# A change to a kernel

A Trainium2 kernel in raw Bass. Each change is traced through the code before it is run; then its result is given, and at the end why.

## The inputs

The reference program's inputs, by name, type and shape:

~~~text
x: float32 [16, 128, 1024]
ctx_4096: float32 [16, 128, 1024]
g_xattn: float32 [2]
g_ffn: float32 [2]
L0_xattn_Wq: float32 [1024, 1024]
L0_xattn_bq: float32 [1024]
L0_xattn_Wk: float32 [1024, 1024]
L0_xattn_bk: float32 [1024]
L0_xattn_Wv: float32 [1024, 1024]
L0_xattn_bv: float32 [1024]
L0_xattn_interference: float32 [16, 4, 4]
L0_xattn_amp: float32 [1]
L0_xattn_Wo: float32 [1024, 1024]
L0_xattn_bo: float32 [1024]
L0_ffn_W: float32 [1024, 1024]
L0_ffn_bias: float32 [1024]
L0_ffn_A: float32 [16, 16, 1024]
L0_ffn_Bf: float32 [16, 1024, 16]
L0_ffn_coeffs: float32 [16]
L0_ffn_scales: float32 [16]
L1_xattn_Wq: float32 [128, 128]
L1_xattn_bq: float32 [128]
L1_xattn_Wk: float32 [128, 128]
L1_xattn_bk: float32 [128]
L1_xattn_Wv: float32 [128, 128]
L1_xattn_bv: float32 [128]
L1_xattn_Wo: float32 [128, 128]
L1_xattn_bo: float32 [128]
L1_ffn_weight: float32 [1024, 1024]
L1_ffn_bias: float32 [1024]
L1_ffn_centroids: float32 [64, 1024]
L1_ffn_assignments: int32 [1024]
~~~

## The kernel

This version passes the check below. Parts that the changes do not touch are left out, as marked.

~~~python
from contextlib import ExitStack
import numpy as np
import concourse.bass as bass
from concourse import mybir
F32 = mybir.dt.float32
F32R = mybir.dt.float32r
BF16 = mybir.dt.bfloat16
I32 = mybir.dt.int32
ALU = mybir.AluOpType
ACT = mybir.ActivationFunctionType
X = mybir.AxisListType.X
P = 128
B = 16
D = 1024
NC = D // P
TOK = B * P
M = 4
HD = 16
HP = 32
UH = 8
NU = D // (UH * HD)
WIN, PADL = 16, 8
TSTEP = P - WIN
NT1 = 9
NCL = 64
QS = 0.25
RAW = 4
START = 32
def done(t):
    return t + START + 1
def free(t, depth=2):
    return t + START + 1 - depth
def t_range(i):
    if i == 0:
        return 0, PADL + TSTEP, 0
    t0 = PADL + TSTEP * i
    return t0, TSTEP if i < NT1 - 1 else D - t0, t0 - PADL
# ... lines 38 to 49 left out
def scope(nc, ctx):
    def sb(name, shape, dt=F32):
        return ctx.enter_context(nc.sbuf_tensor(name, shape, dt))
    def ps(name, shape, dt=F32):
        return ctx.enter_context(nc.psum_tensor(name, shape, dt))
    def sem(name):
        ctx.sems.append(nc.alloc_semaphore(name=name))
        return ctx.sems[-1]
    return sb, ps, sem
def begin(eng, *sems):
    for s in sems:
        eng.sem_inc(s, START)
def one_ahead(eng, turns, first, second, started=False):
# ... lines 63 to 73 left out
        sb, ps, sem = scope(nc, ctx)
# ... lines 75 to 83 left out
        unit = sb("unit", [P, D])
# ... lines 85 to 138 left out
    def __init__(self, nc, ctx, e, name, src, scale=1.0, share=None, raw=None):
        sb, ps, sem = scope(nc, ctx)
        self.e, self.src, self.scale = e, src, scale
# ... lines 142 to 173 left out
        at = (slice(None), slice(4 * h, 4 * h + 4), bass.ts(RAW * i + k, P))
# ... lines 175 to 199 left out
        sb, ps, sem = scope(nc, ctx)
        self.src, self.lowrank, self.raw, self.a, self.bt = src, lowrank, raw, a, bt
# ... lines 202 to 212 left out
        for dst, src in ((self.ce[:, 0, :], co), (self.ce[:, 1, :], sc),
                         (self.bt, bt.rearrange("(k p) n -> p k n", p=P)),
                         (self.a, a.rearrange("(k p) n -> p k n", p=P))):
# ... lines 216 to 263 left out
        sb, ps, sem = scope(nc, ctx)
        self.rows = src.rearrange("(o p) c -> o p c", p=P)
# ... lines 266 to 297 left out
        sb, ps, sem = scope(nc, ctx)
# ... lines 299 to 330 left out
    G = B // 2
    with Stage(nc) as ctx:
        sb, ps, sem = scope(nc, ctx)
# ... lines 334 to 338 left out
        tb = ps("q_tb", [P, 4, 512]); qb = ps("q_qb", [P, 4, 512])
        x_in = [sem(f"q_x_in{k}") for k in range(4)]
        normed = sem("q_normed"); turned = sem("q_turned"); xhi = sem("q_xhi"); xlo = sem("q_xlo")
# ... lines 342 to 435 left out
    G = B // 2
    with Stage(nc) as ctx:
        sb, ps, sem = scope(nc, ctx)
# ... lines 439 to 538 left out
def staggered(eng, units, per_loop, stages, between=None, at=0, started=()):
    top = max(lead for lead, _ in stages)
    assert top <= per_loop
    def step(i, s, last):
        for lead, f in stages:
            place = s + lead
            if place < 0 or (last and place >= per_loop) or (s < 0 and f in started):
                continue
            turn = i + 1 if place >= per_loop else i
            f(per_loop * turn + place % per_loop, place % per_loop, turn)
    for s in range(-top, 0):
        if between and s == at:
            between()
        step(0, s, False)
    if between and at == 0:
        between()
    turns = units // per_loop
    with eng.Fori(0, turns - 1) as i:
        for s in range(per_loop):
            step(i, s, False)
    for s in range(per_loop):
        step(turns - 1, s, True)
class Units:
    def __init__(self, layer):
        self.layer = layer
        self.per_batch = NU if layer == 0 else NT1
        self.group = 4 if layer == 0 else 3
        self.per_loop = 16 if layer == 0 else 36
        self.batches = self.per_loop // self.per_batch
        self.groups = self.per_loop // self.group
        self.ahead = self.group + 4
    def rows(self, s):
        return P if self.layer == 0 else t_range(s % NT1)[1]
    def group_rows(self, s):
        first = s - s % self.group
        return max(self.rows(first + j) for j in range(self.group))
    def first(self, s):
        return s % self.per_batch == 0
    def group_first(self, s):
        return s % self.group == 0
    def group_last(self, s):
        return s % self.group == self.group - 1
    def nth_group(self, s, i):
# ... lines 582 to 589 stand in the diff
    G, L, upb = un.group, un.ahead, un.per_batch
    R = UH * G
    E = layer
    D3 = 2 + E
    with Stage(nc) as ctx:
        sb, ps, sem = scope(nc, ctx)
        if layer == 0:
            pairs, length, shifts = 16, P, 1
        else:
            pairs, length, shifts = 4, D, G
# ... lines 600 to 633 stand in the diff
        block = ctx.enter_context(nc.Block())
        def twice(a):
            return a.rearrange("r p x -> (r p) x").unsqueeze(1).to_broadcast([64, 2, a.shape[2]])
        def by_head(bank):
            return bank.rearrange("p b (h x) -> p (b h) x", h=4)
        def place(s):
            if layer == 0:
                return s // 4, slice(4 * (s % 4), 4 * (s % 4) + 4), slice(0, P), slice(0, P)
            t0, m, w0 = t_range(s % NT1)
            return s // NT1, slice(0, 4), slice(t0, t0 + m), slice(w0, w0 + P)
        @block.sync
# ... lines 645 to 652 stand in the diff
                    return
                slot, b = s // 4, un.batches * i + s // NU
                sp.wait_ge(st_done, done(u - 13))
                part = slice(s // 4 % 2 * pairs * P, (s // 4 % 2 + 1) * pairs * P)
                sp.dma_start(qs[:, slot].rearrange("p s t -> p (s t)").bitcast(F32),
                             twice(e.q0[b][:, :, part])).then_inc(qk_in[slot], 16)
                sp.dma_start(ks[:, slot].rearrange("p s t -> p (s t)").bitcast(F32),
                             e.k0[b][:, :, part].rearrange("r j x -> (r j) x")).then_inc(qk_in[slot], 16)
            def load_batch(u, s, i):
                if s % NT1:
                    return
                slot, b = s // NT1, un.batches * i + s // NT1
                sp.wait_ge(st_done, done(u - 28))
                sp.dma_start(qs[:, slot].rearrange("p s t -> p (s t)").bitcast(F32),
                             twice(e.q1[b])).then_inc(qk_in[slot], 16)
                sp.dma_start(ks[:, slot].rearrange("p s t -> p (s t)").bitcast(F32),
                             e.k1[b].rearrange("r j x -> (r j) x")).then_inc(qk_in[slot], 16)
            def load_values(u, s, i):
                if s % upb:
                    return
                slot, b = s // upb % 2, un.batches * i + s // upb
                sp.wait_ge(v_ready, free(b))
                flat = vraw[:, slot]
                if layer == 0:
                    sp.dma_start(flat, e.v0[b]).then_inc(v_in[slot], 16)
                else:
                    rows = e.v1[b]
                    windows = bass.AP(rows.tensor, rows.offset, [[P, P], [TSTEP * P, NT1], [1, P]])
                    sp.dma_start(flat, windows).then_inc(v_in[slot], 16)
            def store(u, s, i):
                slot, b = s // upb % 2, un.batches * i + s // upb
# ... lines 684 to 704 stand in the diff
                w.start(pool)
            def values(b, s, nth):
                pool.wait_ge(v_in[s], 16 * (nth + 1))
# ... lines 708 to 722 stand in the diff
                        w.load(pool, i)
                    for s in range(2):
                        values(2 * i + s, s, i)
# ... lines 726 to 728 left out
            def batch_values(u, s, i):
                if un.first(s):
                    values(un.batches * i + s // upb, s // upb % 2, un.batches // 2 * i + s // upb // 2)
            def mask(u, s, i):
                m = un.rows(s)
                kind = {None: 1, 0: 0, 1: 2}[un.edge(s)]
                pool.wait_ge(expd, done(u))
# ... lines 736 to 742 stand in the diff
            staggered(pool, B * upb, un.per_loop, [(2, mask), (6, batch_values)])
        @block.vector
        def _(dve):
# ... lines 746 to 752 stand in the diff
                m = un.rows(s)
                dve.wait_ge(scored, done(u))
                to = nmax[0:m, s // G % 2, :].rearrange("p (a x) -> p a x", a=2)
                if layer == 0:
                    to = to[:, :, 4 * (s % 4):4 * (s % 4) + 4]
                else:
                    to = to.rearrange("p a (j t) -> p a t j", t=G)[:, :, s % G, :]
                if un.edge(s) is None:
                    dve.tensor_reduce(to, s_bank[0:m].rearrange("p b (h x) -> p b h x", h=4), X, ALU.max,
                                      negate=True).then_inc(maxed, 1)
                    return
                nth = 2 * un.batches * i + 2 * (s // NT1) + un.edge(s)
# ... lines 765 to 794 stand in the diff
                act.wait_ge(valued, free(u, D3))
                act.activation(pt[:, s % D3, :, 0:m], by_head(st_bank[:, 2 * k:2 * k + 2, :])[:, :, 0:m],
                               ACT.Exp).then_inc(expd, 1)
            def shift(u, s, i):
                if not un.group_last(s):
                    return
                g, k, mg = un.nth_group(s, i), s // G % 2, un.group_rows(s)
# ... lines 802 to 808 stand in the diff
                    return
                for tile in range(G):
# ... lines 811 to 829 stand in the diff
                if layer == 0:
                    if s % 4 == 0:
                        pe.wait_ge(qk_in[slot], 32 * (i + 1))
                elif un.first(s):
                    pe.wait_ge(qk_in[slot], 32 * (i + 1))
                pe.wait_ge(maxed, free(u, 1))
                if layer == 1:
                    kind = {None: 1, 0: 0, 1: 2}[un.edge(s)]
                    for bank in range(2):
                        pe.matmul(s_bank[0:m, bank, :], identb[:, 0:m],
                                  band[:, kind, :, :].rearrange("p h t -> p (h t)"), start=True, stop=False,
                                  skip_group_check=True)
                for j in range(4):
                    for half in range(2):
                        at = slice(64 * half, 64 * half + 64)
                        a = pe.matmul(s_bank[0:m, half, j * P:(j + 1) * P], qs[at, slot, js.start + j, q],
                                      ks[at, slot, js.start + j, k], start=layer == 0, stop=True,
                                      skip_group_check=True)
                a.then_inc(scored, 1)
            def turn_max(u, s, i):
                if not un.group_last(s):
# ... lines 851 to 858 stand in the diff
                if un.group_first(s):
                    nth = un.groups // 2 * i + s // G // 2
                    pe.wait_ge(shift_in[s // G % 2], 16 * shifts * (nth + 1))
                pe.wait_ge(expd, free(u))
                for j in range(4):
                    for half in range(2):
                        at = slice(64 * half, 64 * half + 64)
                        a = pe.matmul(st_bank[:, st + half, j * P:j * P + m], ks[at, slot, js.start + j, k],
                                      qs[at, slot, js.start + j, q], start=True, stop=True,
                                      skip_group_check=True)
# ... lines 869 to 898 stand in the diff
    with Stage(nc) as ctx:
        sb, ps, sem = scope(nc, ctx)
        if ln_on:
            ln = Norm(nc, ctx, n + "ln")
        xin = sb(n + "xin", [P, 4, D])
        rows = sb(n + "rows", [P, 4, D])
# ... lines 905 to 907 left out
        tb = ps(n + "tb", [P, 4, 512]); gb = ps(n + "gb", [P, 4, 512])
        bias_in = sem(n + "bias_in"); masked = sem(n + "masked")
        x_in = [sem(n + f"x_in{k}") for k in range(4)]
        ready = sem(n + "ready") if ln_on else None
        turned = sem(n + "turned"); xhi = sem(n + "xhi"); xlo = sem(n + "xlo"); mm = sem(n + "mm")
        based = sem(n + "based"); gated = sem(n + "gated"); summed = sem(n + "res_added")
        out_sem = [sem(n + f"out{k}") for k in range(2)]
        block = ctx.enter_context(nc.Block())
        loads = 1 if ln_on else 2
        halves = lambda a: a.rearrange("p (a b) -> p a b", a=2)
        @block.sync
        def _(sp):
            begin(sp, *out_sem)
            def load(t, s, i):
# ... lines 922 to 928 stand in the diff
                sp.dma_start(dst[t], out[:, s % 2, :]).then_inc(out_sem[s % 2], 16)
            load(0, 0, 0)
            sp.dma_start(biasb[:], bias.partition_broadcast(P)).then_inc(bias_in, 16)
# ... lines 932 to 934 left out
            for k in range(2):
                sp.wait_ge(out_sem[k], 16 * (B // 2) + START)
# ... lines 937 to 941 left out
        def _(dve):
# ... lines 943 to 946 left out
            if mask is not None:
                dve.tensor_tensor(biasb[:], biasb[:], mask, ALU.mult).then_inc(masked, 1)
            if mask is not None:
                dve.wait_ge(masked, 1)
            def normalise(t, s, i):
                k = s % 2
                dve.wait_ge(x_in[s], 16 * loads * (i + 1))
                if ln_on:
                    dve.wait_ge(turned, free(t))
                    ln.run(dve, t, k, xin[:, s, :], rows[:, k, :]).then_inc(ready, 1)
                    dve.wait_ge(ready, done(t))
                dve.scalar_tensor_tensor(xin[:, s, :], biasb[:], gate(t), xin[:, s, :],
                                         ALU.mult, ALU.add).then_inc(based, 1)
            def turned_lo(t, s, i):
# ... lines 961 to 967 stand in the diff
                k = s % 2
                dve.wait_ge(mm, done(t))
                dve.wait_ge(based, t + 1)
                dve.wait_ge(out_sem[k], 16 * (2 * i + s // 2) + START)
                if mask is None:
                    dve.scalar_tensor_tensor(halves(out[:, k, :]), gb[:, 2 * k:2 * k + 2, :], gate(t),
                                             halves(xin[:, s, :]), ALU.mult, ALU.add).then_inc(summed, 1)
                    return
                dve.scalar_tensor_tensor(halves(out[:, k, :]), gb[:, 2 * k:2 * k + 2, :], gate(t),
                                         halves(mask), ALU.mult, ALU.mult).then_inc(gated, 1)
                dve.wait_ge(gated, t + 1)
                dve.tensor_tensor(out[:, k, :], out[:, k, :], xin[:, s, :], ALU.add).then_inc(summed, 1)
            staggered(dve, B, 4, [(2, normalise), (1, turned_lo), (0, output)])
        @block.scalar
        def _(act):
# ... lines 983 to 1005 stand in the diff
                return three_passes(pe, gb[:, 2 * k + h, :], lambda x, c: xt[x][:, k, c, :],
                                    lambda y, c: (w.hi, w.lo)[y][:, c, h * 512:(h + 1) * 512], range(NC))
            def first_half(t, s, i):
                pe.wait_ge(xlo, done(t))
                pe.wait_ge(summed, free(t))
                half(t, s, 0)
# ... lines 1012 to 1021 stand in the diff
        ln1 = Norm(nc, ctx, "fln"); ln2 = Norm(nc, ctx, "pln")
        shared = sb("f0_shared", [P, 8, D])
        w = LowRankWeight(nc, ctx, "f0", e.i["WfT0"], (e.i["A0"], e.i["BfT0"], e.i["coeffs"], e.i["scales"]),
# ... lines 1025 to 1030 left out
        wt = sb("p1_wt", [P, 4, P]); b = sb("p1_b", [P, 4]); bvb = sb("p1_bvb", [P, P])
        xn = sb("p1_xn", [P, 2, D]); cin = sb("p1_cin", [P, 2, D]); vout = sb("p1_v", [P, 2, NC, P])
        banks = ps("f0_banks", [P, 8, 512])
        tb, gb, pb, vb = banks[:, 0:2, :], banks[:, 2:4, :], banks[:, 4:6, :], banks[:, 6:8, :]
        w_in = sem("p1_w_in"); scaled = sem("p1_scaled"); bias_in = sem("f0_bias_in")
        x_in = [sem(f"f0_x_in{k}") for k in range(4)]; c_in = [sem(f"p1_c_in{k}") for k in range(2)]
        ready = sem("f0_ready"); turned = sem("f0_turned"); xhi = sem("f0_xhi"); xlo = sem("f0_xlo")
        mm = sem("f0_mm"); based = sem("f0_based"); summed = sem("f0_res_added")
        normed = sem("p1_normed"); pmm = [sem("p1_qmm"), sem("p1_kmm")]; hi = [sem("p1_qhi"), sem("p1_khi")]
        lo = [sem("p1_qlo"), sem("p1_klo")]; vmm = sem("p1_vmm"); vdone = sem("p1_vdone")
        x_out = [sem(f"f0_x_out{k}") for k in range(2)]; v_out = [sem(f"p1_v_out{k}") for k in range(2)]
        qk_out = [[sem(f"p1_{c}_out{k}") for k in range(2)] for c in "qk"]
        block = ctx.enter_context(nc.Block())
        halves = lambda a: a.rearrange("p (a b) -> p a b", a=2)
# ... lines 1045 to 1168 left out
        def _(pe):
# ... lines 1170 to 1187 left out
            def project(j, other, late):
                def run(t, s, i):
# ... lines 1190 to 1194 left out
                    src = (cin if j else xn)[:, s % 2, :]
# ... lines 1196 to 1212 left out
def select(nc, e, w):
    with Stage(nc) as ctx:
        sb, ps, sem = scope(nc, ctx)
        ln = Norm(nc, ctx, "seln")
# ... lines 1217 to 1233 stand in the diff
        out_sem = [sem(f"se_out{k}") for k in range(2)]
        block = ctx.enter_context(nc.Block())
        halves = lambda a: a.rearrange("p (a b) -> p a b", a=2)
        def batches(eng, stages):
            pairs = [(lead, lambda t, place, i, f=f: f(t, place % 2, place, i)) for lead, f in stages]
            staggered(eng, B, 4, pairs)
        @block.sync
        def _(sp):
            begin(sp, *out_sem)
            for dst, src in ((wt[:], e.i["WT1"][:, 3, :]), (b[:], e.i["b1"]),
                             (cent[:], e.i["centT"].rearrange("(c p) n -> p c n", p=P)),
# ... lines 1245 to 1252 stand in the diff
                sp.wait_ge(summed, done(t))
                sp.dma_start(e.x3[t], x3[:, s, :]).then_inc(out_sem[s], 16)
            batches(sp, [(3, load), (0, store)])
            for k in range(2):
                sp.wait_ge(out_sem[k], 16 * (B // 2) + START)
# ... lines 1258 to 1267 left out
        def _(dve):
# ... lines 1269 to 1290 left out
            def choose(t, s, place, i):
                dve.wait_ge(expd, done(t))
                dve.tensor_reduce(total[:], ex[:, s, :], X, ALU.add).then_inc(small, 1)
                dve.wait_ge(small, 4 * t + 1)
                dve.reciprocal(share[:], total[:]).then_inc(small, 1)
                dve.wait_ge(small, 4 * t + 2)
                dve.tensor_scalar(hits[:], ex[:, s, :], share[:, 0:1], 0.01, ALU.mult, ALU.is_gt).then_inc(small, 1)
# ... lines 1298 to 1301 left out
                dve.tensor_scalar(e.token_gate[:, bass.ds(t, 1)], any_[:], e.gate[:, 3:4], None,
                                  ALU.mult).then_inc(chosen, 1)
            batches(dve, [(3, residual), (1, lowest), (0, choose)])
# ... lines 1305 to 1320 stand in the diff
                act.wait_ge(logit, free(t))
                act.activation(xt[:, s].rearrange("p (a c) t -> p a (c t)", a=2), xb[:], ACT.Copy).then_inc(x_out, 1)
            def exponential(t, s, place, i):
# ... lines 1324 to 1339 stand in the diff
                pe.wait_ge(x_out, free(t, 1))
                for c in range(NC):
                    m = pe.transpose(xb[:, c // 4, c % 4 * P:(c % 4 + 1) * P], xn[:, s, c * P:(c + 1) * P],
                                     e.ident[:])
                m.then_inc(x_turned, 1)
            def logits(t, s, place, i):
                pe.wait_ge(x_out, done(t))
                pe.wait_ge(expd, free(t, 1))
# ... lines 1348 to 1354 stand in the diff
            for h in range(2):
                m = pe.matmul(ob[:, h, :], sel[:], onehot[:, h * 512:(h + 1) * 512], start=True, stop=True)
            m.then_inc(fin_pe, 1)
# ... lines 1358 to 1365 left out
        e.row_mask = scope(nc, ctx)[0]("row_mask", [P, D])
# ... lines 1367 to 1369 left out
def program(nc, ins, out, stages=99):
    e = Env()
    e.i = ins
    dram = lambda name, shape, dt=F32: nc.dram_tensor(name, shape, dt).ap()
    e.q0 = dram("q0", [B, 32, 2, 32 * P]); e.k0 = dram("k0", [B, 32, 4, 32 * P])
    e.v0 = dram("v0", [B, P, D])
# ... lines 1376 to 1382 stand in the diff
        e.gate = sb("gate", [P, 4])
        e.token_gate = sb("token_gate", [P, B])
        e.out = out
        e.bqf = sb("bqf", [P, NC]); e.bkf = sb("bkf", [P, NC]); e.bvf = sb("bvf", [P, D])
# ... lines 1387 to 1389 left out
def layout(x, ctx_4096, g_xattn, g_ffn, L0_xattn_Wq, L0_xattn_bq, L0_xattn_Wk, L0_xattn_bk, L0_xattn_Wv, L0_xattn_bv,
           L0_xattn_interference, L0_xattn_amp, L0_xattn_Wo, L0_xattn_bo, L0_ffn_W, L0_ffn_bias, L0_ffn_A, L0_ffn_Bf,
           L0_ffn_coeffs, L0_ffn_scales, L1_xattn_Wq, L1_xattn_bq, L1_xattn_Wk, L1_xattn_bk, L1_xattn_Wv,
           L1_xattn_bv, L1_xattn_Wo, L1_xattn_bo, L1_ffn_weight, L1_ffn_bias, L1_ffn_centroids,
           L1_ffn_assignments):
    part, free_ = np.arange(P)[:, None], np.arange(P)[None, :]
    h, d, i = part // 64, part // 4 % 16, part % 4
# ... lines 1397 to 1422 stand in the diff
    c = np.ascontiguousarray
    f = np.float32
    return {
# ... lines 1426 to 1432 stand in the diff
        "x": x, "ctx": ctx_4096, "ctxT": c(ctx_4096.reshape(TOK, D).T),
        "Wq0": L0_xattn_Wq, "Wk0": L0_xattn_Wk, "Wv0": L0_xattn_Wv,
        "bq0": col(L0_xattn_bq), "bk0": col(L0_xattn_bk), "bv0": col(L0_xattn_bv),
        "WoT0": c(L0_xattn_Wo.T[heads0]), "bo0": L0_xattn_bo,
        "WfT0": c(L0_ffn_W.T), "bf0": L0_ffn_bias,
# ... lines 1438 to 1444 stand in the diff
    }
def kernel(**inputs):
    import concourse.bacc as bacc
# ... lines 1448 to 1456 left out
~~~

## The check

Each version is built for the chip and then run in the instruction-level simulator with its race detector on. The run must end, and the outputs must be finite and agree with the reference within bounds. A version can fail by a data race, a semaphore race, a deadlock, NaN or inf, wrong values, a read of memory that it has not written, or a refusal by the build. The simulator fills memory that was never written with NaN and refuses most reads of bytes that still belong to an earlier tile. The race detector takes semaphore waits and drains, with what follows from them, as order. Queue order serves between TensorE's matmuls and transposes, except in the row-tile case below; on another engine it does not order a compute instruction's write after an earlier compute instruction's read, whatever the distance. It also counts as data races, when nothing orders them, two engines on one PSUM bank and 32-partition quadrant, reads included; two matmuls from different row tiles of one tiling mode into one bank and quadrant; and two Pool instructions in which different Q7 cores both read or both write the same 16 partitions, the cores being counted from each operand's start partition. A wait on an engine's compute instruction covers its earlier compute instructions. Most reads of SBUF or PSUM bytes last written under another tensor's name are refused, padding included.

## Change 1, to the kernel above

~~~diff
--- before.py
+++ after.py
@@ -582,8 +582,6 @@
         return self.groups * i + s // self.group
     def edge(self, s):
         return {0: 0, NT1 - 1: 1}.get(s % NT1) if self.layer == 1 else None
-    def group_edge(self, s):
-        return {0: 0, NT1 // 3 - 1: 1}.get(s % NT1 // 3) if self.layer == 1 else None
 def attend(nc, e, layer, w=None):
     un = Units(layer)
     n = f"a{layer}_"
@@ -600,34 +598,35 @@
         qs = sb(n + "qs", [P, 4, pairs, length], F32R)
         ks = sb(n + "ks", [P, 4, pairs, length], F32R)
         vraw = sb(n + "vraw", [P, 2, upb * P])
-        vz = sb(n + "vz", [P, 2, 4 * upb, 3 * HD])
-        ones = sb(n + "ones", [P, 3 * HD])
-        nmax = sb(n + "nmax", [P, 2, R])
+        vpad = sb(n + "vpad", [P, 2, UH * upb, HP])
+        nmax = sb(n + "nmax", [P, 2, R], F32R)
         nrow = sb(n + "nrow", [R, 2, P], F32R)
         pt = sb(n + "pt", [P, D3, UH, P])
-        rinv = sb(n + "rinv", [P, 2, P])
-        att = sb(n + "att", [P, 2, D])
+        osb = sb(n + "osb", [P, 2, 2, P])
+        rinv = sb(n + "rinv", [P, 2, UH])
+        att = sb(n + "att", [P, 2, upb * P])
+        stores = 1 if layer == 0 else 3
         mark = sb(n + "mark", [P, 1])
         if layer == 1:
             bandf = sb(n + "bandf", [P, 2, 3, P])
             band = sb(n + "band", [P, 3, 4, P], BF16)
             bandi = sb(n + "bandi", [P, 3, P], I32)
             identb = sb(n + "identb", [P, P], BF16)
-            edges = sb(n + "edges", [P, 2])
+            edges = sb(n + "edges", [P, 2, 2])
             raw = sb(n + "raw", [P, UH])
-            pad_ln = sb(n + "pad_ln", [R, 2, P])
-            pad_sel = sb(n + "pad_sel", [R, 4, 2 * HD])
-            pad_in = sb(n + "pad_in", [R, 2, P])
-            pad_exp = sb(n + "pad_exp", [R, 2, P])
+            low = sb(n + "low", [P, 2, UH])
+            epad = sb(n + "epad", [P, 2, UH])
+            den = sb(n + "den", [P, UH])
         s_bank = ps(n + "s_bank", [P, 2, 512]); st_bank = ps(n + "st_bank", [P, 4, 512])
-        n_bank = ps(n + "n_bank", [P, 1, 512]); o_bank = ps(n + "o_bank", [P, 1, 512])
+        b_bank = ps(n + "b_bank", [P, 1, 512]); o_bank = ps(n + "o_bank", [P, 1, 512])
         zeroed = sem(n + "zeroed"); const = sem(n + "const")
         qk_in = [sem(n + f"qk_in{k}") for k in range(4)]
         v_in = [sem(n + f"v_in{k}") for k in range(2)]
         v_ready = sem(n + "v_ready")
         scored = sem(n + "scored"); maxed = sem(n + "maxed"); turned = sem(n + "turned"); rowed = sem(n + "rowed")
         shift_in = [sem(n + f"shift_in{k}") for k in range(2)]
-        padded = sem(n + "padded"); pad_done = sem(n + "pad_done"); padmax = sem(n + "padmax")
+        padmax = sem(n + "padmax"); lowed = sem(n + "lowed"); pad_done = sem(n + "pad_done")
+        ev_o = sem(n + "ev_o"); back = sem(n + "back")
         masked = sem(n + "masked"); st_done = sem(n + "st_done"); expd = sem(n + "expd"); valued = sem(n + "valued")
         inv = sem(n + "inv"); normed = sem(n + "normed")
         out_sem = [sem(n + f"out{k}") for k in range(2)]
@@ -645,8 +644,7 @@
         def _(sp):
             begin(sp, *out_sem)
             if layer == 1:
-                for dst, src in ((bandf[:], e.i["band"]), (edges[:], e.i["edges"]), (pad_ln[:], e.i["pad_ln"]),
-                                 (pad_sel[:], e.i["pad_sel"])):
+                for dst, src in ((bandf[:], e.i["band"]), (edges[:], e.i["edges"])):
                     sp.dma_start(dst, src).then_inc(const, 16)
             def load_half(u, s, i):
                 if s % 4:
@@ -684,21 +682,27 @@
                 if s % upb != upb - 1:
                     return
                 sp.wait_ge(normed, done(u))
-                sp.dma_start((e.att0 if layer == 0 else e.att1)[b], att[:, slot, :]).then_inc(out_sem[slot], 16)
+                if layer == 0:
+                    sp.dma_start(e.att0[b], att[:, slot, :]).then_inc(out_sem[slot], 16)
+                    return
+                for t0, m, tile, tiles in ((*t_range(0)[:2], 0, 1), (*t_range(1)[:2], 1, NT1 - 2),
+                                           (*t_range(NT1 - 1)[:2], NT1 - 1, 1)):
+                    dst = e.att1[b][t0:t0 + m * tiles, :].rearrange("(n r) o -> r n o", n=tiles)
+                    src = att[0:m, slot, tile * P:(tile + tiles) * P].rearrange("p (n o) -> p n o", n=tiles)
+                    sp.dma_start(dst, src).then_inc(out_sem[slot], 16)
             if layer == 0:
                 staggered(sp, B * upb, un.per_loop, [(0, store), (14, load_half), (10, load_values)])
             else:
                 staggered(sp, B * upb, un.per_loop, [(0, store), (18, load_batch), (14, load_values)])
             for k in range(2):
-                sp.wait_ge(out_sem[k], 16 * (B // 2) + START)
+                sp.wait_ge(out_sem[k], 16 * stores * (B // 2) + START)
         @block.gpsimd
         def _(pool):
             pool.memset(mark[:], 0.0)
-            pool.memset(nmax[:], 0.0)
-            pool.memset(ones[:], 1.0)
-            pool.memset(vz[:], 0.0).then_inc(zeroed, 1)
+            pool.memset(nmax[:].bitcast(F32), 0.0)
+            pool.memset(vpad[:], 0.0).then_inc(zeroed, 1)
             pool.wait_ge(zeroed, 1)
-            pool.memset(ones[:, HD:2 * HD], 0.0).then_inc(zeroed, 1)
+            pool.memset(vpad[:, :, :, HD:HD + 1], 1.0).then_inc(zeroed, 1)
             pool.wait_ge(zeroed, 2)
             begin(pool, v_ready)
             if w:
@@ -708,15 +712,12 @@
                 pool.wait_ge(valued, upb * (b - 1) + START)
                 pool.wait_ge(v_ready, free(b, 1))
                 pool.tensor_tensor(mark[:], mark[:], mark[:], ALU.mult)
-                for a in range(2):
-                    dst = vz[:, s, :, 2 * HD * a:2 * HD * a + HD]
-                    if layer == 0:
-                        src = vraw[:, s].rearrange("p (o a d m) -> p a m o d", a=2, d=HD, m=4)[:, a]
-                        cp = pool.tensor_copy(dst.rearrange("p (m o) d -> p m o d", m=4), src)
-                    else:
-                        src = vraw[:, s].rearrange("p (x a d) -> p a x d", a=2, d=HD)[:, a]
-                        cp = pool.tensor_copy(dst, src)
-                cp.then_inc(v_ready, 1)
+                if layer == 0:
+                    pool.tensor_copy(vpad[:, s, :, 0:HD].rearrange("p (m x) d -> p m x d", m=4),
+                                     vraw[:, s].rearrange("p (x d m) -> p m x d", d=HD, m=4)).then_inc(v_ready, 1)
+                else:
+                    pool.tensor_copy(vpad[:, s, :, 0:HD],
+                                     vraw[:, s].rearrange("p (h d) -> p h d", d=HD)).then_inc(v_ready, 1)
             if layer == 0:
                 with pool.Fori(0, B // 2) as i:
                     if w:
@@ -736,7 +737,7 @@
                 p = pt[:, s % D3, :, 0:m]
                 pool.tensor_tensor(p.bitcast(I32), p.bitcast(I32), bandi[:, kind, 0:m].unsqueeze(1).to_broadcast([P, UH, m]),
                                    ALU.mult).then_inc(masked, 1)
-            pool.wait_ge(const, 64)
+            pool.wait_ge(const, 32)
             pool.tensor_copy(bandi[:], bandf[:, 1]).then_inc(zeroed, 1)
             pool.wait_ge(zeroed, 3)
             begin(pool, masked)
@@ -746,7 +747,7 @@
             begin(dve, maxed, normed)
             dve.wait_ge(zeroed, 2)
             if layer == 1:
-                dve.wait_ge(const, 64)
+                dve.wait_ge(const, 32)
                 dve.tensor_copy(band[:], bandf[:, 0].unsqueeze(2).to_broadcast([P, 3, 4, P]))
                 dve.tensor_copy(identb[:], e.ident[:]).then_inc(const, 1)
             def maximum(u, s, i):
@@ -765,30 +766,36 @@
                 dve.tensor_reduce(raw[0:m, :], by_head(s_bank)[0:m], X, ALU.max, negate=True).then_inc(padmax, 1)
                 dve.wait_ge(padmax, nth + 1)
                 dve.tensor_scalar(to, raw[0:m, :].rearrange("p (a j) -> p a j", a=2),
-                                  edges[0:m, un.edge(s):un.edge(s) + 1], None, ALU.min).then_inc(maxed, 1)
-            def pads(u, s, i):
-                ed = un.group_edge(s)
-                if ed is None or not un.group_last(s):
-                    return
-                dve.wait_ge(rowed, un.nth_group(s, i) + 1)
-                mg = un.group_rows(s)
-                dve.tensor_tensor(pad_in[:, ed, 0:mg], nrow[:, s // G % 2, 0:mg].bitcast(F32), pad_ln[:, ed, 0:mg],
-                                  ALU.add).then_inc(padded, 1)
+                                  edges[0:m, un.edge(s), 1:2], None, ALU.min).then_inc(maxed, 1)
+                dve.wait_ge(maxed, done(u))
+                dve.tensor_scalar(low[0:m, un.edge(s), :].rearrange("p (a j) -> p a j", a=2), to.bitcast(F32), 0.0,
+                                  None, ALU.min).then_inc(lowed, 1)
             def divide(u, s, i):
                 m, k = un.rows(s), s % 2
-                dve.wait_ge(valued, done(u))
-                dve.reciprocal(rinv[:, k, 0:m], o_bank[:, 0, P:P + m]).then_inc(inv, 1)
-                dve.wait_ge(inv, u + 1)
-                slot = s // upb % 2
-                if un.first(s):
-                    dve.wait_ge(out_sem[slot], 16 * (un.batches // 2 * i + s // upb // 2) + START)
-                to = slice(s % upb * P, s % upb * P + P) if layer == 0 else place(s)[2]
-                dve.tensor_tensor(att[:, slot, to], o_bank[:, 0, 0:m], rinv[:, k, 0:m],
+                dve.wait_ge(back, done(u))
+                o = b_bank[0:m, 0, 0:2 * P].rearrange("p (h d) -> p h d", d=HP)
+                if un.edge(s) is None:
+                    steps = u + 1 if layer == 0 else u + 2 * un.batches * i + 2 * (s // NT1) + 2
+                    dve.reciprocal(rinv[0:m, k, :], o[:, :, HD]).then_inc(inv, 1)
+                else:
+                    ed = un.edge(s)
+                    steps = u + 2 * un.batches * i + 2 * (s // NT1) + 2 + ed
+                    dve.wait_ge(pad_done, 2 * un.batches * i + 2 * (s // NT1) + ed + 1)
+                    dve.scalar_tensor_tensor(den[0:m, :], epad[0:m, ed, :], edges[0:m, ed, 0:1], o[:, :, HD],
+                                             ALU.mult, ALU.add).then_inc(inv, 1)
+                    dve.wait_ge(inv, steps - 1)
+                    dve.reciprocal(rinv[0:m, k, :], den[0:m, :]).then_inc(inv, 1)
+                dve.wait_ge(inv, steps)
+                slot, unit = s // upb % 2, s % upb
+                if unit == 0:
+                    dve.wait_ge(out_sem[slot], 16 * stores * (un.batches // 2 * i + s // upb // 2) + START)
+                dve.tensor_tensor(att[0:m, slot, unit * P:(unit + 1) * P].rearrange("p (h d) -> p h d", d=HD),
+                                  o[:, :, 0:HD], rinv[0:m, k, :].unsqueeze(2).to_broadcast([m, UH, HD]),
                                   ALU.mult).then_inc(normed, 1)
-            staggered(dve, B * upb, un.per_loop, [(0, divide), (L - 1 + E, pads), (L + 1 + E, maximum)])
+            staggered(dve, B * upb, un.per_loop, [(0, divide), (L + 1 + E, maximum)])
         @block.scalar
         def _(act):
-            begin(act, expd)
+            begin(act, expd, ev_o)
             def exponential(u, s, i):
                 m, k = un.rows(s), s % 2
                 act.wait_ge(st_done, done(u))
@@ -802,7 +809,7 @@
                 nth = un.groups // 2 * i + s // G // 2
                 act.wait_ge(turned, g + 1)
                 act.wait_ge(shift_in[k], 16 * shifts * nth)
-                act.activation(nrow[:, k, 0:mg], n_bank[0:R, 0, 0:mg], ACT.Copy).then_inc(rowed, 1)
+                act.activation(nrow[:, k, 0:mg], b_bank[0:R, 0, 2 * P:2 * P + mg], ACT.Copy).then_inc(rowed, 1)
                 act.wait_ge(rowed, g + 1)
                 if layer == 0:
                     act.dma_start(qs[0:65:64, s // 4, :, :].bitcast(F32), nrow[:, k, :].bitcast(F32)).then_inc(shift_in[k], 16)
@@ -811,19 +818,25 @@
                     slot, js, q, _ = place(s - s % G + tile)
                     act.dma_start(qs[0:65:64, slot, :, q].bitcast(F32),
                                   nrow[tile:R:G, k, 0:q.stop - q.start].bitcast(F32)).then_inc(shift_in[k], 16)
+            def value_out(u, s, i):
+                m, k = un.rows(s), s % 2
+                act.wait_ge(valued, done(u))
+                act.wait_ge(back, free(u))
+                act.activation(osb[:, k, :, 0:m], o_bank[:, 0, 0:2 * P].rearrange("p (g t) -> p g t", g=2)[:, :, 0:m],
+                               ACT.Copy).then_inc(ev_o, 1)
             def pads(u, s, i):
-                ed = un.group_edge(s)
-                if ed is None or not un.group_last(s):
-                    return
-                act.wait_ge(padded, 2 * un.batches * i + 2 * (s // NT1) + ed + 1)
-                act.activation(pad_exp[:, ed, 0:un.group_rows(s)], pad_in[:, ed, 0:un.group_rows(s)], ACT.Exp).then_inc(pad_done, 1)
-            staggered(act, B * upb, un.per_loop, [(2 + E, exponential), (L - 2 + E, pads), (L + E, shift)])
+                ed = un.edge(s)
+                if ed is not None:
+                    m, nth = un.rows(s), 2 * un.batches * i + 2 * (s // NT1) + ed
+                    act.wait_ge(lowed, nth + 1)
+                    act.activation(epad[0:m, ed, :], low[0:m, ed, :], ACT.Exp).then_inc(pad_done, 1)
+            staggered(act, B * upb, un.per_loop, [(L + E, shift), (2 + E, exponential), (1, value_out), (4, pads)])
         @block.tensor
         def _(pe):
-            begin(pe, scored, st_done, valued)
+            begin(pe, scored, st_done, valued, back)
             pe.wait_ge(zeroed, 2)
             if layer == 1:
-                pe.wait_ge(const, 65)
+                pe.wait_ge(const, 33)
             def score(u, s, i):
                 slot, js, q, k = place(s)
                 m = un.rows(s)
@@ -851,8 +864,9 @@
                     return
                 g, mg = un.nth_group(s, i), un.group_rows(s)
                 pe.wait_ge(maxed, done(u))
-                pe.wait_ge(rowed, g)
-                pe.transpose(n_bank[0:R, 0, 0:mg], nmax[0:mg, s // G % 2, :], e.ident[0:mg, 0:mg]).then_inc(turned, 1)
+                pe.wait_ge(normed, done(u - L - E - 1))
+                pe.transpose(b_bank[0:R, 0, 2 * P:2 * P + mg], nmax[0:mg, s // G % 2, :].bitcast(F32),
+                             e.ident[0:mg, 0:mg]).then_inc(turned, 1)
             def score_t(u, s, i):
                 slot, js, q, k = place(s)
                 m, st = un.rows(s), 2 * (s % 2)
@@ -869,30 +883,29 @@
                 a.then_inc(st_done, 1)
             def value(u, s, i):
                 m, k = un.rows(s), s % D3
-                slot, ed = s // upb % 2, un.edge(s)
+                slot = s // upb % 2
                 if un.first(s):
                     pe.wait_ge(v_ready, done(un.batches * i + s // upb))
                 pe.wait_ge(masked if layer else expd, done(u))
+                pe.wait_ge(ev_o, free(u, 1))
+                for half in range(2):
+                    for j in range(4):
+                        a = pe.matmul(o_bank[32 * j:32 * j + 32, 0, half * P:half * P + m],
+                                      vpad[:, slot, UH * (s % upb) + 2 * j + half, :], pt[:, k, 4 * half + j, 0:m],
+                                      start=True, stop=True, skip_group_check=True)
+                a.then_inc(valued, 1)
+            def turn_back(u, s, i):
+                m, k = un.rows(s), s % 2
+                pe.wait_ge(ev_o, done(u))
                 pe.wait_ge(normed, free(u, 1))
-                if ed is not None:
-                    pe.wait_ge(pad_done, 2 * un.batches * i + 2 * (s // NT1) + ed + 1)
-                for half in range(2):
-                    at = slice(HD * half, HD * half + 2 * HD)
-                    for j in range(4):
-                        pe.matmul(o_bank[32 * j:32 * j + 32, 0, 0:m], vz[:, slot, 4 * (s % upb) + j, at],
-                                  pt[:, k, 4 * half + j, 0:m], start=half == 0, stop=half == 1, skip_group_check=True)
-                for half in range(2):
-                    at = slice(HD * half, HD * half + 2 * HD)
-                    for j in range(4):
-                        a = pe.matmul(o_bank[32 * j:32 * j + 32, 0, P:P + m], ones[:, at],
-                                      pt[:, k, 4 * half + j, 0:m], start=half == 0, stop=half == 1 and ed is None,
-                                      skip_group_check=True)
-                if ed is not None:
-                    for j in range(4):
-                        a = pe.matmul(o_bank[32 * j:32 * j + 32, 0, P:P + m], pad_sel[:, j, :],
-                                      pad_exp[:, ed, 0:m], start=False, stop=True, skip_group_check=True)
-                a.then_inc(valued, 1)
-            staggered(pe, B * upb, un.per_loop, [(L + 1 + E, score), (2 + E, score_t), (1, value), (L + E, turn_max)])
+                turned_with = s + L + E
+                ended = isinstance(i, int) and un.per_loop * i + turned_with >= B * upb
+                if un.group_last(turned_with) and not ended:
+                    pe.wait_ge(rowed, un.nth_group(turned_with, i) + 1)
+                for g in range(2):
+                    a = pe.transpose(b_bank[0:m, 0, g * P:(g + 1) * P], osb[:, k, g, 0:m], e.ident[:])
+                a.then_inc(back, 1)
+            staggered(pe, B * upb, un.per_loop, [(L + 1 + E, score), (2 + E, score_t), (L + E, turn_max), (1, value), (0, turn_back)])
 def gemm(nc, e, name, w, src, resid, gate, bias, dst, mask=None):
     n = name + "_"
     ln_on = src is None
@@ -922,7 +935,7 @@
                 sp.wait_ge(summed, free(t, 4))
                 sp.dma_start(xin[:, s, :], resid[t]).then_inc(x_in[s], 16)
                 if not ln_on:
-                    sp.wait_ge(xlo, free(t, 4))
+                    sp.wait_ge(turned, free(t, 4))
                     sp.dma_start(rows[:, s, :], src[t]).then_inc(x_in[s], 16)
             def store(t, s, i):
                 sp.wait_ge(summed, done(t))
@@ -961,7 +974,7 @@
                 k = s % 2
                 dve.wait_ge(xhi, done(t))
                 dve.tensor_tensor(xt[1][:, k].rearrange("p (a c) t -> p a (c t)", a=2),
-                                  tb[:, 2 * k:2 * k + 2, :] if ln_on else halves(rows[:, s, :]),
+                                  tb[:, 2 * k:2 * k + 2, :],
                                   xt[0][:, k].rearrange("p (a c) t -> p a (c t)", a=2).bitcast(F32),
                                   ALU.subtract).then_inc(xlo, 1)
             def output(t, s, i):
@@ -983,23 +996,23 @@
             begin(act, xhi)
             def turned_hi(t, s, i):
                 k = s % 2
-                if ln_on:
-                    act.wait_ge(turned, done(t))
-                else:
-                    act.wait_ge(x_in[s], 16 * loads * (i + 1))
+                act.wait_ge(turned, done(t))
                 act.wait_ge(mm, free(t))
                 act.activation(xt[0][:, k].rearrange("p (a c) t -> p a (c t)", a=2),
-                               tb[:, 2 * k:2 * k + 2, :] if ln_on else halves(rows[:, s, :]), ACT.Copy).then_inc(xhi, 1)
+                               tb[:, 2 * k:2 * k + 2, :], ACT.Copy).then_inc(xhi, 1)
             staggered(act, B, 4, [(0, turned_hi)])
         @block.tensor
         def _(pe):
             begin(pe, turned, mm)
             def turn(t, s, i):
-                pe.wait_ge(ready, done(t))
+                if ln_on:
+                    pe.wait_ge(ready, done(t))
+                else:
+                    pe.wait_ge(x_in[s], 16 * loads * (i + 1))
                 pe.wait_ge(xlo, free(t))
                 for c in range(NC):
                     m = pe.transpose(tb[:, 2 * (s % 2) + c // 4, c % 4 * P:(c % 4 + 1) * P],
-                                     rows[:, s % 2, c * P:(c + 1) * P], e.ident[:])
+                                     rows[:, s % 2 if ln_on else s, c * P:(c + 1) * P], e.ident[:])
                 m.then_inc(turned, 1)
             def half(t, s, h):
                 k = s % 2
@@ -1012,10 +1025,7 @@
             def second_half(t, s, i):
                 half(t, s, 1).then_inc(mm, 1)
             w.ready(pe)
-            if ln_on:
-                staggered(pe, B, 4, [(0, first_half), (1, turn), (0, second_half)])
-            else:
-                staggered(pe, B, 4, [(0, first_half), (0, second_half)])
+            staggered(pe, B, 4, [(0, first_half), (1, turn), (0, second_half)])
 def ffn0_project1(nc, e):
     with Stage(nc) as ctx:
         sb, ps, sem = scope(nc, ctx)
@@ -1217,17 +1227,17 @@
         wt = sb("se_wt", [P, P]); b = sb("se_b", [P, 4]); gbo = sb("se_gbo", [P, 1])
         cent = sb("se_cent", [P, NC, NCL]); iota = sb("se_iota", [NCL, 1])
         assign = sb("se_assign", [NCL, D], I32); onehot = sb("se_onehot", [NCL, D])
-        a_in = sb("se_a", [P, 4, D]); x2 = sb("se_x2", [P, 4, D])
-        delta = sb("se_delta", [P, 2, D])
+        a_in = sb("se_a", [P, 4, NC, P]); x2 = sb("se_x2", [P, 4, D])
+        att_t = sb("se_att_t", [P, 2, D]); delta = sb("se_delta", [P, 2, D])
         x3 = sb("se_x3", [P, 2, D]); xn = sb("se_xn", [P, 2, D]); xt = sb("se_xt", [P, 2, NC, P])
         low = sb("se_low", [P, 2, 2]); ex = sb("se_ex", [P, 2, NCL]); total = sb("se_total", [P, 1]); share = sb("se_share", [P, 1])
         hits = sb("se_hits", [P, NCL]); seen = sb("se_seen", [P, NCL]); any_ = sb("se_any", [P, 1])
         ones = sb("se_ones", [P, 1]); sel = sb("se_sel", [NCL, P])
-        ob = ps("se_ob", [P, 4, 512]); xb = ps("se_xb", [P, 2, 512])
+        ab = ps("se_ab", [P, 2, 512]); ob = ps("se_ob", [P, 2, 512]); xb = ps("se_xb", [P, 2, 512])
         lb = ps("se_lb", [P, 1, 512]); cb = ps("se_cb", [P, 1, 512])
         w_in = sem("se_w_in"); prep = sem("se_prep")
         a_in_sem = [sem(f"se_a_in{k}") for k in range(4)]; x2_in = [sem(f"se_x2_in{k}") for k in range(4)]
-        o_mm = sem("se_o_mm"); o_out = sem("se_o_out")
+        a_turned = sem("se_a_turned"); a_out = sem("se_a_out"); o_mm = sem("se_o_mm"); o_out = sem("se_o_out")
         summed = sem("se_summed"); normed = sem("se_normed"); x_turned = sem("se_x_turned")
         x_out = sem("se_x_out"); logit = sem("se_logit"); lowed = sem("se_lowed"); expd = sem("se_expd")
         small = sem("se_small"); lows = sem("se_lows"); chosen = sem("se_chosen"); fin = sem("se_fin"); fin_pe = sem("se_fin_pe")
@@ -1245,8 +1255,8 @@
                              (iota[:], e.i["iota"]), (assign[:], e.i["assign"].partition_broadcast(NCL))):
                 sp.dma_start(dst, src).then_inc(w_in, 16)
             def load(t, s, place, i):
-                sp.wait_ge(o_mm, free(t, 4))
-                sp.dma_start(a_in[:, place, :], e.att1[t]).then_inc(a_in_sem[place], 16)
+                sp.wait_ge(a_turned, free(t, 4))
+                sp.dma_start(a_in[:, place], e.att1[t].rearrange("(c p) o -> p c o", p=P)).then_inc(a_in_sem[place], 16)
                 sp.wait_ge(summed, free(t, 4))
                 sp.dma_start(x2[:, place, :], e.x2[t]).then_inc(x2_in[place], 16)
             def store(t, s, place, i):
@@ -1305,16 +1315,20 @@
             dve.wait_ge(fin_pe, 1)
             dve.tensor_scalar(sel[:], cb[0:NCL, 0, 0:1].to_broadcast([NCL, P]), 1.0, None, ALU.min).then_inc(fin, 1)
             dve.wait_ge(fin_pe, 2)
-            dve.tensor_copy(halves(e.row_mask[:]), ob[:, 0:2, :]).then_inc(fin, 1)
+            dve.tensor_copy(halves(e.row_mask[:]), ob[:]).then_inc(fin, 1)
             dve.wait_ge(fin, 2)
         @block.scalar
         def _(act):
-            begin(act, o_out, x_out, expd)
+            begin(act, a_out, o_out, x_out, expd)
             act.wait_ge(prep, 2)
+            def attention_out(t, s, place, i):
+                act.wait_ge(a_turned, done(t))
+                act.wait_ge(o_mm, free(t))
+                act.activation(halves(att_t[:, s, :]), ab[:], ACT.Copy).then_inc(a_out, 1)
             def projected(t, s, place, i):
                 act.wait_ge(o_mm, done(t))
                 act.wait_ge(summed, free(t))
-                act.activation(halves(delta[:, s, :]), ob[:, 2 * s:2 * s + 2, :], ACT.Identity, bias=gbo[:],
+                act.activation(halves(delta[:, s, :]), ob[:], ACT.Identity, bias=gbo[:],
                                scale=e.gate[:, 1:2]).then_inc(o_out, 1)
             def rows_out(t, s, place, i):
                 act.wait_ge(x_turned, done(t))
@@ -1324,16 +1338,22 @@
                 act.wait_ge(lowed, done(t))
                 act.activation(ex[:, s, :], lb[:, 0, 0:NCL], ACT.Exp, bias=low[:, s, 1:2],
                                scale=10.0).then_inc(expd, 1)
-            batches(act, [(3, projected), (2, rows_out), (1, exponential)])
+            batches(act, [(3, projected), (4, attention_out), (2, rows_out), (1, exponential)])
         @block.tensor
         def _(pe):
-            begin(pe, o_mm, x_turned, logit)
+            begin(pe, a_turned, o_mm, x_turned, logit)
             pe.wait_ge(prep, 2)
+            def turn_attention(t, s, place, i):
+                pe.wait_ge(a_in_sem[place], 16 * i + 16)
+                pe.wait_ge(a_out, free(t, 1))
+                for c in range(NC):
+                    m = pe.transpose(ab[:, c // 4, c % 4 * P:(c % 4 + 1) * P], a_in[:, place, c, :], e.ident[:])
+                m.then_inc(a_turned, 1)
             def project(t, s, place, i):
-                pe.wait_ge(a_in_sem[place], 16 * i + 16)
-                pe.wait_ge(o_out, free(t))
+                pe.wait_ge(a_out, done(t))
+                pe.wait_ge(o_out, free(t, 1))
                 for h in range(2):
-                    m = pe.matmul(ob[:, 2 * s + h, :], wt[:], a_in[:, place, h * 512:(h + 1) * 512], start=True, stop=True)
+                    m = pe.matmul(ob[:, h, :], wt[:], att_t[:, s, h * 512:(h + 1) * 512], start=True, stop=True)
                 m.then_inc(o_mm, 1)
             def turn_rows(t, s, place, i):
                 pe.wait_ge(normed, done(t))
@@ -1348,7 +1368,7 @@
                 for c in range(NC):
                     m = pe.matmul(lb[:, 0, 0:NCL], xt[:, s, c, :], cent[:, c, :], start=(c == 0), stop=(c == NC - 1))
                 m.then_inc(logit, 1)
-            batches(pe, [(3, project), (2, turn_rows), (1, logits)])
+            batches(pe, [(3, project), (4, turn_attention), (2, turn_rows), (1, logits)])
             pe.wait_ge(chosen, done(B - 1))
             pe.matmul(cb[0:NCL, 0, 0:1], seen[:], ones[:], start=True, stop=True).then_inc(fin_pe, 1)
             pe.wait_ge(fin, 1)
@@ -1376,7 +1396,7 @@
     e.att0 = dram("att0", [B, P, D])
     e.x1 = dram("x1", [B, P, D]); e.x2 = dram("x2", [B, P, D]); e.x3 = dram("x3", [B, P, D])
     e.q1 = dram("q1", [B, 32, 2, 4 * D]); e.k1 = dram("k1", [B, 32, 4, 4 * D])
-    e.v1 = dram("v1", [B, D, P]); e.att1 = dram("att1", [B, P, D])
+    e.v1 = dram("v1", [B, D, P]); e.att1 = dram("att1", [B, D, P])
     with ExitStack() as ctx:
         sb, ps, sem = scope(nc, ctx)
         e.ident = sb("ident_sb", [P, P]); e.fold = sb("fold", [P, NC, P])
@@ -1397,26 +1417,21 @@
     d2, h2 = free_ // 4 % 16, free_ // 2 % 2
     j = 2 * (free_ % 2) + free_ // 64
     same = (h == h2) & (d == d2)
-    u0, j0, a0, d0 = np.ix_(np.arange(NU), np.arange(4), np.arange(2), np.arange(HD))
-    pp, o0 = (4 * u0 + j0) // NC, (4 * u0 + j0) % NC
-    heads0 = (o0 * P + pp // 2 * 64 + d0 * M + 2 * (pp % 2) + a0).reshape(-1)
+    mh, blk, odd, d3 = np.arange(4)[:, None, None, None], np.arange(NC)[:, None, None], np.arange(2)[:, None], np.arange(HD)
+    heads0 = (blk * P + mh // 2 * 64 + d3 * M + 2 * (mh % 2) + odd).reshape(4, 2, 4, 2, HD).transpose(0, 1, 3, 2, 4)
+    heads0 = heads0.reshape(-1)
+    heads1 = (np.arange(4)[:, None] * 32 + np.arange(2)[:, None, None] * HD + np.arange(HD)).reshape(-1)
     pairs1 = (np.arange(4) * 32 + np.arange(32)[:, None]).reshape(-1)
-    band, edges = np.full((P, 2, 3, P), 0.0, np.float32), np.zeros((P, 2), np.float32)
+    band, edges = np.full((P, 2, 3, P), 0.0, np.float32), np.zeros((P, 2, 2), np.float32)
     for n, tile in enumerate((0, 1, NT1 - 1)):
         t0, m, w0 = t_range(tile)
         off = w0 + free_ - (t0 + part)
         band[:, 0, n, :] = np.where((off >= -PADL) & (off < WIN - PADL), 0.0, -1e30)
         band[:, 1, n, :] = band[:, 0, n, :].T == 0
-    pad_ln, pad_sel = np.full((2, 4, 3, 2, P), -1e30, np.float32), np.zeros((2, 4, 3, 4, 2, HD), np.float32)
     for n, tile in enumerate((0, NT1 - 1)):
         t = t_range(tile)[0] + np.arange(P)
-        count = np.maximum(0, PADL - t) + np.maximum(0, t + WIN - PADL - D)
-        count[t_range(tile)[1]:] = 0
-        edges[:, n] = np.where(count > 0, 0.0, 3e38)
-        pad_ln[:, :, tile % 3, n, :] = np.where(count > 0, np.log(np.maximum(count, 1)), -1e30)
-    for a in range(2):
-        for j2 in range(4):
-            pad_sel[a, j2, :, j2, a, :] = 1.0
+        edges[:, n, 0] = np.maximum(0, PADL - t) + np.maximum(0, t + WIN - PADL - D)
+        edges[:, n, 1] = np.where(edges[:, n, 0] > 0, 0.0, 3e38)
     col = lambda b: np.ascontiguousarray(b.reshape(-1, P).T)
     coef = np.broadcast_to(L0_xattn_interference.reshape(NC, 2, 1, M, M), (NC, 2, HD, M, M))
     er = lambda w: np.ascontiguousarray(np.broadcast_to(w[:, None], (16, 16)).reshape(2, P).T)
@@ -1426,7 +1441,7 @@
         "ident": np.eye(P, dtype=f),
         "rep_mask": same.astype(f),
         "perm": (same & (i == j)).astype(f),
-        "band": band, "edges": edges, "pad_ln": pad_ln.reshape(24, 2, P), "pad_sel": pad_sel.reshape(24, 4, 2 * HD),
+        "band": band, "edges": edges,
         "iota": np.arange(NCL, dtype=f)[:, None],
         "coef": c(coef.reshape(NC, P, M).transpose(1, 0, 2)),
         "amp": L0_xattn_amp, "g_xattn": g_xattn, "g_ffn": g_ffn,
@@ -1438,7 +1453,7 @@
         "A0": c(L0_ffn_A.reshape(256, D)), "BfT0": c(L0_ffn_Bf.transpose(0, 2, 1).reshape(256, D)),
         "coeffs": er(L0_ffn_coeffs), "scales": er(L0_ffn_scales),
         "WT1": c(np.stack([w.T for w in (L1_xattn_Wq[pairs1], L1_xattn_Wk[pairs1], L1_xattn_Wv,
-                                       L1_xattn_Wo)], 1)),
+                                       L1_xattn_Wo[:, heads1])], 1)),
         "b1": c(np.stack([L1_xattn_bq[pairs1], L1_xattn_bk[pairs1], L1_xattn_bv, L1_xattn_bo], 1)), "bv1": L1_xattn_bv,
         "WfT1": c(L1_ffn_weight.T), "bf1": L1_ffn_bias,
         "centT": c(L1_ffn_centroids.T), "assign": L1_ffn_assignments,
~~~

### Trace

**Step 1. Hunks in order.**
- `group_edge` is removed.
- `attend` tiles: `vz`, `ones` and the `pad_*` tiles go. `vpad`, `osb`, `low`, `epad`, `den` and `stores` come, `nmax` becomes F32R, and `rinv`, `att`, `edges` are reshaped. `n_bank` becomes `b_bank`. Semaphores `lowed`, `ev_o`, `back` are new.
- SP: two constant loads instead of four, and three stores per layer 1 batch.
- Pool: `vpad` fills and value copies, const count 32.
- DVE: `low` is computed in `maximum`; `divide` reads `b_bank`; DVE `pads` is gone.
- ACT: `value_out`, new `pads`, `shift` listed first.
- PE: `turn_max` waits changed, `value` rewritten, `turn_back` added.
- `gemm`: both variants now turn `rows` through `tb`.
- `select`: `ab`, `att_t`, `turn_attention`, `attention_out`; `ob` shrinks to two banks.
- `e.att1` is [B, D, P]; `layout` has new `heads0`, `heads1`, `edges`.

**Step 2. Space.** `attend` PSUM is 2+4+1+1 = 8 banks; `select` is 2+2+2+1+1 = 8. Layer 1 SBUF: `qs`+`ks` 131072, `vraw` 9216, `vpad` 18432, `pt` 12288, `att` 9216, `osb` 2048, band tiles 7680, the rest about 1700, near 191.7 KB. Visible persistent tiles add about 9 KB, under about 212,800 bytes. Net growth is only about 3 KB.

**Step 3. Value layout.** Does the head order agree? Each `value` matmul takes entry `UH*unit + 2j + half` and writes quadrant j, columns `half*P`. After two transposes, column `g*128 + 32j + d` is head 4*half+j, with the denominator at d=16, where `vpad[..., HD:HD+1]` is 1.0. For layer 0 the copy puts x of m at 16m+x, the old 2(4u+j)+a. `heads0` reshapes to (m, blk hi, j, odd, d) and transposes to (m, blk hi, odd, j, d), the order of `att`. `heads1` broadcasts to (half, j, d) with 32j+16half+d. They agree.

**Step 4. Accumulation bits.** Every `value` matmul has `start=True, stop=True`, and nothing accumulates in `o_bank` or `b_bank`. By the Trainium skill's PSUM page, `first_mm` clears bits and not data, so the second half leaves the first half's numbers intact. All 32 columns of each `vpad` entry are initialised, so `osb` receives all 128 partitions.

**Step 5. `b_bank` in steady state.** Quadrant 0 is shared by `turn_max`, `turn_back`, ACT `shift` and DVE `divide`. At layer 1 step 0, `turn_max(8)` waits `normed, done(-1)`. At step 3, `turn_max(11)` waits `normed, done(2)`, so `divide(2)` is over. ACT then copies columns 256 up. `turn_back(3)` has turned_with = 11 and waits rowed 4 before writing. `divide(3)` waits `back`, so ACT and DVE reads never overlap. `turn_back(4)` waits `normed, free(4,1)`, the divide of unit 3.

**Step 6. `b_bank` in the prologue.** The old `pe.wait_ge(rowed, g)` is gone and no `turn_back` runs before step 0. Can `turn_max` of group 1 overwrite what `shift` of group 0 is reading? Layer 1 runs `turn_max(5)` at step -3, after `score_t(0)`, which waits `shift_in[0]`; those DMAs are issued after ACT's rowed wait. Layer 0 runs `turn_max(7)` at -1, after `score_t(0)` at -2. Then layer 0 `turn_back(0)` has turned_with 8, with no rowed wait; its `ev_o, done(0)` is met by `value_out(0)`, issued after `shift(7)` in ACT's list, and that wait covers the earlier copy.

**Step 7. Last turn.** Layer 1, i=3: 108 + s + 8 reaches 144 at s=28, and `ended` drops the wait exactly where `turn_max` is no longer issued. Inside `Fori` the next turn always exists.

**Step 8. Wait cycles.** PE step s needs `expd(s+1)` or `masked(s+1)`, `ev_o(s)` and `normed(s-1)`, all from step s-1 of the other engines. `rowed` comes from ACT step s, whose first item `shift` needs only `turn_max` of PE step s, already issued. `value_out(s+1)` needs `value(s+1)` and back of s-1. `pads(s+4)` needs DVE step s-5. No cycle forms.

**Step 9. Counts.** `inv`, edge 0 of global batch n: before it u+2n, den makes u+2n+1, reciprocal u+2n+2 = steps. A middle unit gets u+2n+2, including one edge extra. Edge 1 gets u+2n+3. `const` ends at 32 DMA plus 1, matching 33. Out waits use 16*3 per batch.

**Step 10. Small tiles.** `low[0]` is rewritten by `maximum(9)` at step 0, after `divide(0)` waited `pad_done`. `epad[0]` is rewritten by `pads(9)`, which waits `lowed` of an instruction behind that divide. Reuse of `den` follows its reciprocal's wait on `inv`. `nmax` slot 0 is rewritten at unit 6; `scored(6)` followed `maxed(5)`, which covers the `low` read. `rinv` reuse follows `back`, which followed `normed`. `osb` reuse follows `back, free(u)`.

**Step 11. Edge values.** nmax is min(-max, 0) where pads exist, and exp(low) times the count is their zero-score share. Where count is 0, `low` is clamped to at most 0, so the exponent cannot overflow and the product is 0. Each DVE instruction has at most one PSUM tensor input. F32R output of `tensor_reduce` is a max, not a sum; the Trainium skill does not say how a builder treats it.

**Step 12. Layer 1 store.** Rows 0..119, then 120+112*7=904, then 904..1023: all 1024. Sources read only `0:m`, which `divide` wrote.

**Step 13. `gemm`.** `turn` waits both loads (32 per turn), then `xlo, free(t)` before reusing `tb`. ACT and DVE reads of `tb` are split by `xhi`. `rows[:, s]` reload waits `turned, free(t, 4)`, its sole reader.

**Step 14. `select`.** `turn_attention(s+4)` at PE step s needs the load from SP step s+1, behind `store(s)`. That needs `summed(s)`, fed by PE step s-3, so there is no cycle; lead 4 equals per_loop, which the assert permits. `ab` reuse waits `a_out, free(t,1)`, `ob` reuse `o_out, free(t,1)`, and `att_t` reuse `o_mm, free(t)`. The DRAM view (c p) o gives [P, 8, 128], matching the tile.

**Step 15. Weighing.** No fault was found. The riskiest new access is `turn_back`'s write of `b_bank` beside the `shift` read, closed by `pe.wait_ge(rowed, un.nth_group(turned_with, i) + 1)` and, for layer 0's `turn_back(0)`, by its `ev_o` wait; before step 0, `turn_max`'s write beside that read is closed by the `shift_in` wait in `score_t`. Residual doubt lies in hidden SBUF tiles and the F32R `nmax`. The forecast is that the version should pass.

Verdict before the run: it passes the check (chance of passing: 84 in 100).

### Result

The version passed the check.

## Why change 1 passed

A near version deadlocked:

~~~text
DeadlockException: Deadlock detected!
simulate(): machine quiescent with 35 timeline(s) still parked — deadlock:
  core 0 I-4183: parked on SemWait { wait: SyncWait { sync_type: semaphore, id: 128, ant_name: Some("a0_normed"), wait_mode: sem_ge_imm, wait_value: Some(160), wait_reg: None }, receive_overhead_ns: 0 }
  core 0 I-4544: parked on SemWait { wait: SyncWait { sync_type: semaphore, id: 122, ant_name: Some("a0_back"), wait_mode: sem_ge_imm, wait_value: Some(156), wait_reg: None }, receive_overhead_ns: 7 }
[cut]
~~~

From that version to this one:

~~~diff
--- before.py
+++ after.py
@@ -899,6 +899,8 @@
                 pe.wait_ge(ev_o, done(u))
                 pe.wait_ge(normed, free(u, 1))
-                if un.group_last((s + L + E) % un.per_loop):
-                    pe.wait_ge(rowed, un.nth_group((s + L + E) % un.per_loop, i) + un.groups * ((s + L + E) // un.per_loop) + 1)
+                turned_with = s + L + E
+                ended = isinstance(i, int) and un.per_loop * i + turned_with >= B * upb
+                if un.group_last(turned_with) and not ended:
+                    pe.wait_ge(rowed, un.nth_group(turned_with, i) + 1)
                 for g in range(2):
                     a = pe.transpose(b_bank[0:m, 0, g * P:(g + 1) * P], osb[:, k, g, 0:m], e.ident[:])
~~~

The tightest place is quadrant 0 of `b_bank`. PE writes the transposed maxima there, ACT copies them, PE writes `turn_back` and DVE reads it. At the end of each later group, `pe.wait_ge(rowed, un.nth_group(turned_with, i) + 1)` keeps `turn_back` off the bank until ACT has copied. It must ask only for a copy that will exist, and `not ended` ensures that.

The near version lacked that guard. In layer 0, `per_loop` is 16, the lead is 8 and B * upb is 128. The last turn is i = 7. At s = 11 (unit 123), s + 8 = 19 is a group end, so the old wait asked for 28 + 0 + 4 + 1 = 33. `shift` increments `rowed` once per group, 32 in all, so PE stops.

The message fits. One timeline waits for `a0_back` at 156 = done(123), the count that `turn_back(123)` would give; this is likely DVE's `divide(123)`. The wait for `a0_normed` at 160 = done(127) is likely the last store. The PE wait itself is not among the printed lines. In the new code, 112 + 19 = 131 is at least 128, so the wait is skipped, and no later `turn_max` or copy uses the bank. The rule comes from the code: a wait needs an increment that is actually issued.

On a chip. No chip run of this version is shown, and a pass in the simulator leaves that open.

The trace in hindsight. The forecast was right. Step 7 decided it. It worked layer 1 only (108 + 28 + 8 = 144), and the same guard serves layer 0, where the end is reached from s = 8 and first matters at s = 11. Steps 5 and 6 closed the bank's reuse.

Step 8 is false in "`shift` needs only `turn_max` of PE step s": it also waits `shift_in[k]` for `16 * shifts * nth`, met by DMAs that ACT issued for earlier groups, so no cycle follows. The other numbers recount correctly.

Step 15 left a doubt about hidden SBUF tiles. The pass settles that doubt and the builder's acceptance of F32R `nmax`.

To carry over. When a software-pipelined loop waits for a copy that belongs to a stage running ahead, compute the wait value in the last turn for each layer and compare it with the total increments. Skip the wait exactly where the leading stage is no longer issued.
